# A change to a kernel

A Trainium2 kernel in raw Bass. Each change is traced through the code before it is run; then its result is given, and at the end why.

## The inputs

The reference program's inputs, by name, type and shape:

~~~text
x: float32 [2, 512, 128]
ctx_1024: float32 [2, 77, 128]
L0_attn_w_q: float32 [128, 64]
L0_attn_w_k: float32 [128, 64]
L0_attn_w_v1: float32 [128, 64]
L0_attn_w_v2: float32 [64, 128]
L0_xattn_Wq: float32 [128, 128]
L0_xattn_bq: float32 [128]
L0_xattn_Wk: float32 [128, 128]
L0_xattn_bk: float32 [128]
L0_xattn_Wv: float32 [128, 128]
L0_xattn_bv: float32 [128]
L0_xattn_Wp: float32 [128, 128]
L0_xattn_bp: float32 [128]
L0_ffn_rw1: float32 [128, 128]
L0_ffn_rb1: float32 [128]
L0_ffn_rw2: float32 [128, 8]
L0_ffn_rb2: float32 [8]
L0_ffn_ew1: float32 [8, 128, 256]
L0_ffn_eb1: float32 [8, 256]
L0_ffn_ew2: float32 [8, 256, 128]
L0_ffn_eb2: float32 [8, 128]
~~~

## The kernel

This version passes the check below.

~~~python
import concourse.bass as bass
from concourse import mybir
B, S, D = 2, 512, 128
P = 128
NT = S // P
KD = 64
TC = 77
NH, HD = 16, 8
HG = 4
NG = NH // HG
GR = HG * HD
REPS = 3
QR = REPS * GR
MR = 2 * HG
GK = HG * TC
NC = 3
CR = -(-GK // NC)
CROWS = [min(CR, GK - c * CR) for c in range(NC)]
NE, FH, TOPK = 8, 256, 2
FC = FH // P
NU = NE * FC
EPS = 1e-5
MASKED = -3.0e38
S1_ORDER = ("S00 S01 M00 P10 T00 M01 S10 S02 A00 M10 T01 M02 S11 S03 A01 R00 T10 M11 T02 M03 R01 S12 "
            "A10 A02 T11 M12 T03 R02 S13 R10 A11 A03 M13 R03 T12 N00 N01 R11 A12 N02 X01 T13 R12 L00 A13 R13 L01 "
            "N10 N11 N12 X11 L02")
NS = 3
C_ID, C_CAUSAL, C_HMASK, C_VMASK, C_IOTA = 0, 128, 256, 260, 272
C_PICK = 280
C_END = 288
X_WQ, X_WK, X_WV, X_WP = 0, 384, 768, 896
X_BQ, X_BV, X_BP, X_END = 1024, 1028, 1156, 1284
F_RW1, F_RW2, F_RB1, F_EB1, F_RB2, F_END = 0, 128, 136, 137, 153, 161
def schedule():
    out = []
    def add(b, *steps):
        for step in steps:
            name, _, i = step.partition(":")
            out.append((name, b, int(i or 0)))
    def tile1(k, b, n, what):
        steps = {"S": ("scores1",), "M": ("rowmax1", "exp1"), "T": ("probs_T", "probs_copy"),
                 "A": ("attend1",), "R": ("rowinv", "residual1", "stats1")}[what]
        add(b, *(f"{s}:{n}" for s in steps))
    units = [(b, j) for b in range(B) for j in range(NG)]
    def unit(k, name, i=0, per=1):
        if 0 <= k < len(units):
            b, j = units[k]
            out.append((name, b, per * j + i))
    def slot(k):
        unit(k - 1, "keyscores2", 0, NC)
        unit(k + 1, "scores2", 0, NT)
        unit(k - 1, "exp2", 0, NC)
        unit(k + 1, "rowmax2", 0, NT)
        unit(k - 1, "keyscores2", 1, NC)
        unit(k + 1, "scores2", 1, NT)
        unit(k - 1, "exp2", 1, NC)
        unit(k + 1, "rowmax2", 1, NT)
        unit(k, "maxima_T")
        unit(k, "maxima_row")
        unit(k + 2, "query")
        unit(k + 2, "query_hi")
        unit(k + 1, "scores2", 2, NT)
        unit(k - 1, "keyscores2", 2, NC)
        unit(k + 2, "query_lo")
        unit(k + 1, "rowmax2", 2, NT)
        unit(k - 1, "exp2", 2, NC)
        unit(k + 1, "scores2", 3, NT)
        unit(k + 1, "rowmax2", 3, NT)
        unit(k + 1, "max_split")
    add(0, "norm1:0", "norm1:1", "context_T", "context_copy", "keys", "keys_hi", "values",)
    add(0, "x_T:0", "x_copy:0")
    add(1, "norm1:1")
    add(0, "keys_lo", "value_rows", "project1", "g_copy", "val_copy")
    add(1, "keys", "keys_hi", "keys_lo", "values", "value_rows")
    for what in S1_ORDER.split():
        kind, b, n = what[0], int(what[1]), int(what[2])
        if kind == "P":
            add(b, "x_T:0", "x_copy:0", "project1", "g_copy", "val_copy")
        elif kind == "N":
            add(b, f"norm2:{n}")
        elif kind == "X":
            add(b, "x_T:1", "x_copy:1")
        elif kind == "L":
            slot(n - 2)
        else:
            tile1(0, b, n, kind)
    def attend2(b, *parts):
        add(b, *(f"attend2:{p}" for p in parts))
    for k in range(1, len(units) + 1):
        slot(k)
        if k == 5:
            attend2(0, 0, 1)
        if k == 6:
            attend2(0, 2)
            add(0, "den_copy")
            attend2(0, 3)
        if k == 7:
            attend2(0, 4)
            add(0, "den_T", "den_inverse")
            attend2(0, 5)
            add(0, "num_copy")
    add(0, "den_back", "y_scale")
    attend2(1, 0)
    add(0, "project", "residual2", "norm3:0", "norm3:1", "norm3:2")
    attend2(1, 1, 2)
    add(1, "den_copy")
    attend2(1, 3, 4, 5)
    add(1, "num_copy")
    def finish2(b):
        yield ["den_T", "den_inverse"]
        yield ["den_back", "y_scale"]
        yield ["project", "residual2"]
        for part in range(3):
            yield [f"norm3:{part}"]
    def experts(b):
        yield ["t_T:2", "t_copy:2", "router", "router_silu", "t_lo"]
        yield ["hidden:0", "silu:0", "logits", "top2:0", "tanh"]
        yield ["hidden:1", "silu:1", "top2:1"]
        yield ["hidden:2", "weights_T", "silu:2", "weights_copy", "weights_split"]
        yield ["weight_row:0", "scale:0"]
        for u in range(NU):
            step = []
            if u + 1 < NU:
                if (u + 1) % FC == 0:
                    step.append(f"weight_row:{(u + 1) // FC}")
                step.append(f"scale:{u + 1}")
            if 3 <= u + 2 < NU:
                step += [f"hidden:{u + 2}", f"silu:{u + 2}"]
            step.append(f"expert:{u}")
            yield step
        yield ["y_copy", "finish", "add_rows"]
    first = list(experts(0))
    second = list(finish2(1)) + list(experts(1))
    for n in range(max(len(first), len(second))):
        for b, steps in ((0, first), (1, second)):
            if n < len(steps):
                add(b, *steps[n])
    return out
def uses(steps, kinds):
    count, use = [0] * B, {}
    for step, b, i in steps:
        if step in kinds:
            use[step, b, i] = count[b]
            count[b] += 1
    return use
def decoder_block(nc, x, ctx, consts, self_w, cross_w, bk_row, ffn_w, eb2, ew1, ew2, out):
    f32, f32r, bf16, u32, i32 = (mybir.dt.float32, mybir.dt.float32r, mybir.dt.bfloat16,
                                 mybir.dt.uint32, mybir.dt.int32)
    ALU, ACT, AX = mybir.AluOpType, mybir.ActivationFunctionType, mybir.AxisListType
    def sb(name, shape, dt=f32):
        return nc.alloc_sbuf_tensor(name, shape, dt)
    def sb2(name, shape, dt=f32):
        return [sb(f"{name}{b}", shape, dt) for b in range(B)]
    def sem(name):
        return nc.alloc_semaphore(name)
    def sem2(name):
        return [sem(f"{name}{b}") for b in range(B)]
    def r(ap):
        return ap.bitcast(f32r)
    x_sb = sb2("x_sb", [P, NT, D])
    cst = sb("cst", [P, C_END])
    ident = cst[:, C_ID:C_ID + P]
    ident_b = sb("ident_b", [P, P], bf16)
    causal_b = sb("causal_b", [P, P], bf16)
    selfw = sb("selfw", [KD, 4 * P])
    crossw = sb("crossw", [P, X_END])
    bkrow = sb("bkrow", [1, NG * QR + TC])
    ffnw = sb("ffnw", [P, F_END])
    eb2_sb = sb("eb2_sb", [NE, D])
    ctx_sb = sb("ctx_sb", [TC, B, D])
    w1_sb = sb("w1_sb", [P, NE, FH])
    w2_sb = sb("w2_sb", [P, NE, FC, D])
    w1_hi = sb("w1_hi", [P, NE, FH])
    w1_lo = sb("w1_lo", [P, NE, FH])
    stats = sb("stats", [P, 3, B, NT, 6])
    meanvar = sb("meanvar", [P, 3, B, NT, 2])
    ln_var = sb("ln_var", [P, 3, B, NT])
    ln_half = sb("ln_half", [P, 3, B, NT], i32)
    ln_root = sb("ln_root", [P, 3, 4, B, NT], i32)
    ln_tmp = sb("ln_tmp", [P, 3, 6, B, NT])
    xn = sb2("xn", [P, NT, D])
    a_sb = sb("a_sb", [P, P])
    w12 = sb("w12", [P, P])
    xT = sb2("xT", [P, S])
    gT = sb2("gT", [P, S])
    val = sb2("val", [P, NT, D])
    negmax = sb("negmax", [P, B, NT])
    rowsum = sb("rowsum", [P, B, NT])
    rowinv_sb = sb("rowinv", [P, B, NT])
    prob = [[sb(f"prob{b}_{i}", [P, (i + 1) * P]) for i in range(NT)] for b in range(B)]
    probT = [[sb(f"probT{b}_{i}", [P, (i + 1) * P]) for i in range(NT)] for b in range(B)]
    x1 = sb2("x1", [P, NT, D])
    x1b = sb2("x1b", [P, NT, D])
    ctxT = sb("ctxT", [P, B, HG, TC])
    k_split = sb2("k_split", [QR + MR, NG, TC])
    k_diag = sb2("k_diag", [QR + MR, NG, GK])
    v_rows = sb2("v_rows", [CR, NC, D])
    v_diag = sb2("v_diag", [CR, NC, D])
    ones_diag = sb("ones_diag", [CR, NC, GR])
    q_split = [[sb(f"q_split{b}_{j}", [QR + MR, S]) for j in range(NG)] for b in range(B)]
    max2 = sb("max2", [P, B, NG, NT, HG])
    max2_split = sb("max2_split", [P, B, NG, NT, MR])
    prob2 = [[sb(f"prob2_{b}_{n}", [P, S]) for n in range(NG * NC)] for b in range(B)]
    den_inv = sb("den_inv", [P, B, NT, NH])
    den_sb = [prob[b][NT - 1] for b in range(B)]
    num_sb = [probT[b][NT - 1] for b in range(B)]
    den_inv8, yT = val, gT
    x2 = x1b
    res = x_sb
    tT_hi = sb2("tT_hi", [P, S])
    tT_lo = sb2("tT_lo", [P, S])
    logits = sb("logits", [P, B, NT, NE])
    top8 = sb("top8", [P, B, NT, 8])
    top8_at = sb("top8_at", [P, B, NT, 8], u32)
    top_at = sb("top_at", [P, B, NT, TOPK])
    gap = sb("gap", [P, B, NT])
    gap_tanh = sb("gap_tanh", [P, B, NT])
    w_top = sb("w_top", [P, B, TOPK, NT])
    w_hot = sb("w_hot", [P, B, TOPK, NT, NE])
    w_part = sb("w_part", [P, B, TOPK, NT, NE])
    w_all = sb("w_all", [P, B, NT, NE])
    wT_split = sb2("wT_split", [32 + NE, S])
    pick = sb("pick", [32 + NE, NE])
    tT = [prob2[b][0] for b in range(B)]
    routT = [prob2[b][1] for b in range(B)]
    y_sb = [prob2[b][2] for b in range(B)]
    hid = [prob2[b][3:3 + NS] for b in range(B)]
    hidw = [prob2[b][3 + NS:3 + 2 * NS] for b in range(B)]
    wT = [prob2[b][3 + 2 * NS] for b in range(B)]
    out_sb = x1
    bank = [[nc.alloc_psum_tensor(f"bank{b}_{n}", [P, 512], f32) for n in range(4)] for b in range(B)]
    T, U, V, W = ([bank[b][n] for b in range(B)] for n in range(4))
    d_const, d_self, d_ctx, d_cross, d_bk, d_ffn, d_eb2, d_ew1, d_ew2, d_out = (
        sem(n) for n in ("d_const", "d_self", "d_ctx", "d_cross", "d_bk", "d_ffn", "d_eb2", "d_ew1",
                         "d_ew2", "d_out"))
    d_x = sem2("d_x")
    dve_step, pool_step, mask_ready, aw_mm, aw_ready, ctxT_mm, ctxT_ready, ones_ready, pick_ready, w1_ready = (
        sem(n) for n in ("dve_step", "pool_step", "mask_ready", "aw_mm", "aw_ready", "ctxT_mm",
                         "ctxT_ready", "ones_ready", "pick_ready", "w1_ready"))
    norm_ready, norm_T_mm, norm_T_ready = (sem2(n) for n in ("norm_ready", "norm_T_mm", "norm_T_ready"))
    g_mm, g_ready, v_mm, v_ready = (sem2(n) for n in ("g_mm", "g_ready", "v_mm", "v_ready"))
    k_mm, k_hi, k_lo, k_ready = (sem2(n) for n in ("k_mm", "k_hi", "k_lo", "k_ready"))
    v2_mm, v2_rows, v2_ready = (sem2(n) for n in ("v2_mm", "v2_rows", "v2_ready"))
    s_mm, s_max, p_ready = (sem2(n) for n in ("s_mm", "s_max", "p_ready"))
    pT_mm, pT_ready, o_mm, x1_ready, x1b_ready = (
        sem2(n) for n in ("pT_mm", "pT_ready", "o_mm", "x1_ready", "x1b_ready"))
    inv_ready, stat_ready, aggr_ready = (sem2(n) for n in ("inv_ready", "stat_ready", "aggr_ready"))
    q_mm, q_hi, vw_read = (sem2(n) for n in ("q_mm", "q_hi", "vw_read"))
    s2_mm, m_split, tu_mm, tu_read = (sem2(n) for n in ("s2_mm", "m_split", "tu_mm", "tu_read"))
    den_mm, num_mm, den_ready, num_ready, dT_mm, dinv_ready, rT_mm, yT_ready, wp_mm, x2_ready = (
        sem2(n) for n in ("den_mm", "num_mm", "den_ready", "num_ready", "dT_mm", "dinv_ready", "rT_mm", "yT_ready",
                          "wp_mm", "x2_ready"))
    res_ready, tT_hi_ready, tT_lo_ready, hid_mm, rout_ready, lg_mm, lg_ready, gap_ready, tanh_ready = (
        sem2(n) for n in ("res_ready", "tT_hi_ready", "tT_lo_ready", "hid_mm", "rout_ready", "lg_mm",
                          "lg_ready", "gap_ready", "tanh_ready"))
    w_ready, wT_mm, wT_full, wT_hi, wT_lo = (
        sem2(n) for n in ("w_ready", "wT_mm", "wT_full", "wT_hi", "wT_lo"))
    wb_mm, z_mm, silu_ready, hidw_ready, e_mm, y_ready, yo_mm, out_ready = (
        sem2(n) for n in ("wb_mm", "z_mm", "silu_ready", "hidw_ready", "e_mm", "y_ready", "yo_mm",
                          "out_ready"))
    SCHEDULE = schedule()
    vw_use = uses(SCHEDULE, ("query", "scores2"))
    tu_use = {at: n + 1 for at, n in uses(SCHEDULE, ("maxima_T", "keyscores2")).items()}
    x_rows = x.rearrange("b (t p) d -> p b t d", p=P)
    out_rows = out.rearrange("b (t p) d -> p b t d", p=P)
    with nc.Block() as block:
        @block.sync
        def _(sp):
            sp.dma_start(x_sb[0][:, :, :], x_rows[:, 0]).then_inc(d_x[0], 16)
            sp.dma_start(cst[:, :], consts).then_inc(d_const, 16)
            sp.dma_start(x_sb[1][:, :, :], x_rows[:, 1]).then_inc(d_x[1], 16)
            sp.dma_start(w1_sb[:, :, :], ew1.rearrange("e d h -> d e h")).then_inc(d_ew1, 16)
            sp.dma_start(ffnw[:, :], ffn_w).then_inc(d_ffn, 16)
            sp.dma_start(eb2_sb[:, :], eb2).then_inc(d_eb2, 16)
            for b in range(B):
                sp.wait_ge(out_ready[b], 1)
                sp.dma_start(out_rows[:, b], out_sb[b][:, :, :]).then_inc(d_out, 16)
            sp.wait_ge(d_out, 16 * B)
        @block.gpsimd
        def _(pool):
            g = nc.gpsimd
            steps = [0]
            def link(ins):
                steps[0] += 1
                ins.then_inc(pool_step, 1)
                pool.wait_ge(pool_step, steps[0])
            for b in range(B):
                link(g.memset(k_split[b][QR:QR + MR, :, :], 1.0))
            for b in range(B):
                link(g.memset(wT_split[b][:, :], 0.0))
            pool.wait_ge(d_const, 16)
            g.tensor_copy(ident_b[:, :], ident).then_inc(mask_ready, 1)
            g.tensor_copy(causal_b[:, :], cst[:, C_CAUSAL:C_CAUSAL + P]).then_inc(mask_ready, 1)
            vmask = cst[0:CR, C_VMASK:C_VMASK + NC * HG]
            g.tensor_copy(ones_diag[:, :, :].rearrange("p c (h d) -> p (c h) d", d=HD),
                          vmask.unsqueeze(2).broadcast_to([CR, NC * HG, HD])).then_inc(ones_ready, 1)
            hmask = cst[0:QR + MR, C_HMASK:C_HMASK + HG]
            for b in range(B):
                pool.wait_ge(k_lo[b], 1)
                for j in range(NG):
                    g.tensor_tensor(
                        r(k_diag[b][:, j, :]).rearrange("p (h t) -> p h t", h=HG),
                        k_split[b][:, j, :].unsqueeze(1).broadcast_to([QR + MR, HG, TC]),
                        hmask.unsqueeze(2).broadcast_to([QR + MR, HG, TC]), ALU.mult).then_inc(k_ready[b], 1)
            for b in range(B):
                for c in range(NC):
                    k = CROWS[c]
                    pool.wait_ge(v2_rows[b], c + 1)
                    g.tensor_tensor(
                        v_diag[b][0:k, c, :].rearrange("p (j h d) -> p j h d", j=NG, h=HG),
                        v_rows[b][0:k, c, :].rearrange("p (j h d) -> p j h d", j=NG, h=HG),
                        vmask[0:k, c * HG:(c + 1) * HG].unsqueeze(1).unsqueeze(3)
                        .broadcast_to([k, NG, HG, HD]), ALU.mult).then_inc(v2_ready[b], 1)
            g.tensor_copy(r(pick[:, :]), cst[0:32 + NE, C_PICK:C_PICK + NE]).then_inc(pick_ready, 1)
            pool.wait_ge(d_ew1, 16)
            for e in range(NE):
                link(g.tensor_copy(r(w1_hi[:, e, :]), w1_sb[:, e, :]))
                g.tensor_tensor(r(w1_lo[:, e, :]), w1_sb[:, e, :], w1_hi[:, e, :],
                                ALU.subtract).then_inc(w1_ready, 1)
                if e % 4 == 3:
                    b = e // 4
                    pool.wait_ge(x1_ready[b], NT)
                    g.tensor_tensor(x1b[b][:, :, :], x1[b][:, :, :],
                                    crossw[:, X_BP:X_BP + D].unsqueeze(1).broadcast_to([P, NT, D]),
                                    ALU.add).then_inc(x1b_ready[b], 1)
            for b in range(B):
                pool.wait_ge(norm_ready[b], 3 * NT)
                g.tensor_tensor(res[b][:, :, :], x2[b][:, :, :], xn[b][:, :, :], ALU.add).then_inc(res_ready[b], 1)
        @block.scalar
        def _(act):
            a = nc.scalar
            act.dma_start(selfw[:, :], self_w).then_inc(d_self, 16)
            act.dma_start(ctx_sb[:, :, :], ctx.rearrange("b t d -> t b d")).then_inc(d_ctx, 16)
            act.dma_start(crossw[:, :], cross_w).then_inc(d_cross, 16)
            act.dma_start(bkrow[:, :], bk_row).then_inc(d_bk, 16)
            act.dma_start(w2_sb[:, :, :, :], ew2.rearrange("e (c h) d -> h e c d", h=P)).then_inc(d_ew2, 16)
            act.wait_ge(aw_mm, 1)
            a.activation(a_sb[:, :], T[1][:, 0:P], ACT.Copy, scale=float(KD) ** -0.5).then_inc(aw_ready, 1)
            a.activation(w12[:, :], T[1][:, P:2 * P], ACT.Copy).then_inc(aw_ready, 1)
            def x_copy(b, stage):
                act.wait_ge(norm_T_mm[b], stage + 1)
                a.activation(xT[b][:, :], T[b][:, :], ACT.Copy).then_inc(norm_T_ready[b], 1)
            def context_copy(b, _):
                act.wait_ge(ctxT_mm, 1)
                for n in range(B):
                    a.activation(ctxT[:, n, :, :], W[0][:, n * TC:(n + 1) * TC].unsqueeze(1)
                                 .broadcast_to([P, HG, TC]), ACT.Copy).then_inc(ctxT_ready, 1)
            def g_copy(b, _):
                act.wait_ge(g_mm[b], 1)
                a.activation(gT[b][:, :], T[b][:, :], ACT.Copy).then_inc(g_ready[b], 1)
            def keys_hi(b, _):
                act.wait_ge(k_mm[b], 1)
                a.activation(r(k_split[b][0:QR, :, :]),
                             W[b][0:QR, 0:GK].rearrange("p (j t) -> p j t", j=NG), ACT.Copy).then_inc(k_hi[b], 1)
            def exp1(b, n):
                i = NT - 1 - n
                act.wait_ge(s_max[b], n + 1)
                a.activation(prob[b][i][:, :], (V, U)[n % 2][b][:, 0:(i + 1) * P], ACT.Exp,
                             bias=negmax[:, b, i:i + 1], accum_out=rowsum[:, b, i:i + 1]).then_inc(p_ready[b], 1)
            def probs_copy(b, n):
                i = NT - 1 - n
                act.wait_ge(pT_mm[b], n + 1)
                a.activation(probT[b][i][:, :], W[b][:, 0:(i + 1) * P], ACT.Copy).then_inc(pT_ready[b], 1)
            def query_hi(b, j):
                act.wait_ge(q_mm[b], j + 1)
                a.activation(r(q_split[b][j][0:QR, :]), (V, W)[vw_use["query", b, j] % 2][b][0:QR, :],
                             ACT.Identity, bias=crossw[0:QR, X_BQ + j:X_BQ + j + 1]).then_inc(q_hi[b], 1)
            def maxima_row(b, j):
                n = tu_use["maxima_T", b, j]
                act.wait_ge(tu_mm[b], n)
                a.activation(r(q_split[b][j][QR:QR + MR, :]), (T, U)[n % 2][b][0:MR, :],
                             ACT.Copy).then_inc(tu_read[b], 1)
            def exp2(b, at):
                n, c = tu_use["keyscores2", b, at], at % NC
                act.wait_ge(tu_mm[b], n)
                a.activation(prob2[b][at][0:CROWS[c], :], (T, U)[n % 2][b][0:CROWS[c], :],
                             ACT.Exp, scale=float(HD) ** -0.5).then_inc(tu_read[b], 1)
            def den_copy(b, _):
                act.wait_ge(den_mm[b], 1)
                a.activation(den_sb[b][:, :], W[b][:, :], ACT.Copy).then_inc(den_ready[b], 1)
            def num_copy(b, _):
                act.wait_ge(num_mm[b], 1)
                a.activation(num_sb[b][:, :], V[b][:, :], ACT.Copy).then_inc(num_ready[b], 1)
            def t_copy(b, stage):
                act.wait_ge(norm_T_mm[b], stage + 1)
                a.activation(tT[b][:, :], T[b][:, :], ACT.Copy).then_inc(norm_T_ready[b], 1)
                a.activation(r(tT_hi[b][:, :]), T[b][:, :], ACT.Copy).then_inc(tT_hi_ready[b], 1)
            def router_silu(b, _):
                act.wait_ge(d_ffn, 16)
                act.wait_ge(hid_mm[b], 1)
                a.activation(routT[b][:, :], U[b][:, :], ACT.Silu,
                             bias=ffnw[:, F_RB1:F_RB1 + 1]).then_inc(rout_ready[b], 1)
            def tanh(b, _):
                act.wait_ge(gap_ready[b], 1)
                a.activation(gap_tanh[:, b, :], gap[:, b, :], ACT.Tanh, scale=0.5).then_inc(tanh_ready[b], 1)
            def weights_copy(b, _):
                act.wait_ge(wT_mm[b], 1)
                a.activation(wT[b][0:NE, :], V[b][0:NE, :], ACT.Copy).then_inc(wT_full[b], 1)
            def silu(b, u):
                act.wait_ge(z_mm[b], u + 1)
                if u >= NS:
                    act.wait_ge(hidw_ready[b], u - NS + 1)
                a.activation(hid[b][u % NS][:, :], (T, U)[u % 2][b][:, :], ACT.Silu,
                             bias=ffnw[:, F_EB1 + u:F_EB1 + u + 1]).then_inc(silu_ready[b], 1)
            def y_copy(b, _):
                act.wait_ge(e_mm[b], NU)
                a.activation(y_sb[b][:, :], W[b][:, :], ACT.Copy).then_inc(y_ready[b], 1)
            parts = dict(x_copy=x_copy, context_copy=context_copy, g_copy=g_copy, keys_hi=keys_hi, exp1=exp1,
                         probs_copy=probs_copy, query_hi=query_hi, maxima_row=maxima_row, exp2=exp2,
                         den_copy=den_copy, num_copy=num_copy, t_copy=t_copy, router_silu=router_silu,
                         tanh=tanh, weights_copy=weights_copy, silu=silu, y_copy=y_copy)
            for step, b, i in SCHEDULE:
                if step in parts:
                    parts[step](b, i)
        @block.vector
        def _(dve):
            v = nc.vector
            steps = [0]
            def mark(ins):
                steps[0] += 1
                ins.then_inc(dve_step, 1)
            def link(ins):
                mark(ins)
                dve.wait_ge(dve_step, steps[0])
            def row_stats(stage, b, t, src):
                v.bn_stats(stats[:, stage, b, t, :], src[:, t, :]).then_inc(stat_ready[b], 1)
            def reciprocal_root(stage, b, part):
                var, half, root = ln_var[:, stage, b], ln_half[:, stage, b], ln_root[:, stage, :, b]
                if part == 0:
                    link(v.tensor_scalar(var, meanvar[:, stage, b, :, 1], EPS, None, ALU.add))
                    link(v.tensor_scalar(half, var.bitcast(i32), 1, None, ALU.arith_shift_right))
                    link(v.tensor_scalar(root[:, 0], half, -1.0, float(0x5f3759df), ALU.mult, ALU.add))
                for k in ((0,), (1, 2))[part]:
                    y0, y1 = root[:, k].bitcast(f32), root[:, k + 1].bitcast(f32)
                    h0, h1 = ln_tmp[:, stage, 2 * k, b], ln_tmp[:, stage, 2 * k + 1, b]
                    link(v.scalar_tensor_tensor(h0, y0, -0.5, y0, ALU.mult, ALU.mult))
                    link(v.tensor_tensor(h1, h0, var, ALU.mult))
                    link(v.scalar_tensor_tensor(y1, h1, 1.5, y0, ALU.add, ALU.mult))
            def row_aggregates(stage, b):
                dve.wait_ge(stat_ready[b], NT * (stage + 1))
                for t in range(NT):
                    v.bn_aggr(meanvar[:, stage, b, t, :], stats[:, stage, b, t, :]).then_inc(aggr_ready[b], 1)
                dve.wait_ge(aggr_ready[b], NT * (stage + 1))
            def normalise(stage, b, src):
                if stage > 0:
                    dve.wait_ge(norm_T_mm[b], stage)
                for t in range(NT):
                    v.tensor_scalar(xn[b][:, t, :], src[:, t, :], meanvar[:, stage, b, t, 0:1],
                                    ln_root[:, stage, 3, b, t:t + 1].bitcast(f32), ALU.subtract,
                                    ALU.mult).then_inc(norm_ready[b], 1)
            def norm1(b, part):
                if part == 0:
                    for n in range(B):
                        dve.wait_ge(d_x[n], 16)
                        for t in range(NT):
                            row_stats(0, n, t, x_sb[n])
                    for n in range(B):
                        row_aggregates(0, n)
                    for k in range(2):
                        reciprocal_root(0, slice(0, B), k)
                else:
                    normalise(0, b, x_sb[b])
            def norm2(b, part):
                if part == 0:
                    row_aggregates(1, b)
                if part < 2:
                    reciprocal_root(1, b, part)
                else:
                    normalise(1, b, x1[b])
            def norm3(b, part):
                if part == 0:
                    dve.wait_ge(x2_ready[b], 1)
                    for t in range(NT):
                        row_stats(2, b, t, x2[b])
                    row_aggregates(2, b)
                if part < 2:
                    reciprocal_root(2, b, part)
                else:
                    normalise(2, b, x2[b])
            def val_copy(b, _):
                dve.wait_ge(v_mm[b], 1)
                v.tensor_copy(val[b][:, :, :], U[b][:, :].rearrange("p (t d) -> p t d", d=D)
                              ).then_inc(v_ready[b], 1)
            def keys_lo(b, _):
                dve.wait_ge(k_hi[b], 1)
                v.tensor_tensor(r(k_split[b][2 * GR:QR, :, :]),
                                W[b][2 * GR:QR, 0:GK].rearrange("p (j t) -> p j t", j=NG),
                                k_split[b][2 * GR:QR, :, :], ALU.subtract).then_inc(k_lo[b], 1)
            def value_rows(b, _):
                dve.wait_ge(d_cross, 16)
                dve.wait_ge(v2_mm[b], 1)
                for c in range(NC):
                    k = CROWS[c]
                    v.tensor_tensor(v_rows[b][0:k, c, :], V[b][0:k, c * D:(c + 1) * D],
                                    crossw[0:k, X_BV:X_BV + D], ALU.add).then_inc(v2_rows[b], 1)
            def rowmax1(b, n):
                i = NT - 1 - n
                dve.wait_ge(s_mm[b], n + 1)
                v.tensor_reduce(negmax[:, b, i:i + 1], (V, U)[n % 2][b][:, 0:(i + 1) * P], AX.X, ALU.max,
                                negate=True).then_inc(s_max[b], 1)
            def rowinv(b, n):
                i = NT - 1 - n
                dve.wait_ge(p_ready[b], n + 1)
                v.reciprocal(rowinv_sb[:, b, i:i + 1], rowsum[:, b, i:i + 1]).then_inc(inv_ready[b], 1)
            def residual1(b, n):
                i = NT - 1 - n
                dve.wait_ge(inv_ready[b], n + 1)
                dve.wait_ge(o_mm[b], n + 1)
                v.scalar_tensor_tensor(x1[b][:, i, :], T[b][:, i * P:(i + 1) * P],
                                       rowinv_sb[:, b, i:i + 1], x_sb[b][:, i, :], ALU.mult,
                                       ALU.add).then_inc(x1_ready[b], 1)
            def stats1(b, n):
                dve.wait_ge(x1_ready[b], n + 1)
                row_stats(1, b, NT - 1 - n, x1[b])
            def query_lo(b, j):
                dve.wait_ge(q_hi[b], j + 1)
                v.scalar_tensor_tensor(r(q_split[b][j][GR:2 * GR, :]),
                                       (V, W)[vw_use["query", b, j] % 2][b][GR:2 * GR, :],
                                       crossw[GR:2 * GR, X_BQ + j:X_BQ + j + 1],
                                       q_split[b][j][GR:2 * GR, :], ALU.add, ALU.subtract
                                       ).then_inc(vw_read[b], 1)
            def rowmax2(b, at):
                n, j, i = vw_use["scores2", b, at], at // NT, at % NT
                dve.wait_ge(s2_mm[b], at + 1)
                v.tensor_reduce(max2[:, b, j, i, :],
                                (V, W)[n % 2][b][:, 0:GK].rearrange("p (h t) -> p h t", h=HG), AX.X,
                                ALU.max, negate=True).then_inc(vw_read[b], 1)
            def max_split(b, j):
                dve.wait_ge(vw_read[b], vw_use["scores2", b, NT * j + NT - 1] + 1)
                hi, lo = max2_split[:, b, j, :, 0:HG], max2_split[:, b, j, :, HG:MR]
                link(v.tensor_copy(r(hi), max2[:, b, j, :, :]))
                v.tensor_tensor(r(lo), max2[:, b, j, :, :], hi, ALU.subtract).then_inc(m_split[b], 1)
            def den_inverse(b, _):
                dve.wait_ge(dT_mm[b], 1)
                link(v.reciprocal(den_inv[:, b, :, :],
                                  W[b][:, :].rearrange("p (t h d) -> p t h d", t=NT, d=HD)[:, :, :, 0]))
                v.tensor_copy(den_inv8[b][:, :, :].rearrange("p t (h d) -> p t h d", d=HD),
                              den_inv[:, b, :, :].unsqueeze(3).broadcast_to([P, NT, NH, HD])
                              ).then_inc(dinv_ready[b], 1)
            def y_scale(b, _):
                dve.wait_ge(rT_mm[b], 1)
                dve.wait_ge(num_ready[b], 1)
                v.tensor_tensor(yT[b][:, :], num_sb[b][:, :], W[b][:, :], ALU.mult).then_inc(yT_ready[b], 1)
            def residual2(b, _):
                dve.wait_ge(wp_mm[b], 1)
                dve.wait_ge(x1b_ready[b], 1)
                v.tensor_tensor(x2[b][:, :, :], x1b[b][:, :, :],
                                V[b][:, :].rearrange("p (t d) -> p t d", d=D), ALU.add).then_inc(x2_ready[b], 1)
            def t_lo(b, _):
                dve.wait_ge(tT_hi_ready[b], 1)
                v.tensor_tensor(r(tT_lo[b][:, :]), T[b][:, :], tT_hi[b][:, :],
                                ALU.subtract).then_inc(tT_lo_ready[b], 1)
            def top2(b, part):
                lg = logits[:, b]
                if part == 0:
                    dve.wait_ge(d_ffn, 16)
                    dve.wait_ge(lg_mm[b], 1)
                    link(v.tensor_tensor(lg, V[b][:, 0:NT * NE].rearrange("p (t e) -> p t e", e=NE),
                                         ffnw[:, F_RB2:F_RB2 + NE].unsqueeze(1).broadcast_to([P, NT, NE]),
                                         ALU.add))
                    for t in range(NT):
                        mark(v.max(top8[:, b, t, :], lg[:, t, :]))
                    dve.wait_ge(dve_step, steps[0])
                    v.tensor_tensor(gap[:, b, :], top8[:, b, :, 1], top8[:, b, :, 0],
                                    ALU.subtract).then_inc(gap_ready[b], 1)
                    for t in range(NT):
                        mark(v.max_index(top8_at[:, b, t, :], top8[:, b, t, :], lg[:, t, :]))
                    dve.wait_ge(dve_step, steps[0])
                    mark(v.tensor_copy(top_at[:, b, :, :], top8_at[:, b, :, 0:TOPK]))
                    return
                dve.wait_ge(dve_step, steps[0])
                for k in range(TOPK):
                    mark(v.tensor_tensor(w_hot[:, b, k], cst[:, C_IOTA:C_IOTA + NE].unsqueeze(1)
                                         .broadcast_to([P, NT, NE]),
                                         top_at[:, b, :, k].unsqueeze(2).broadcast_to([P, NT, NE]),
                                         ALU.is_equal))
                dve.wait_ge(tanh_ready[b], 1)
                for k in range(TOPK):
                    mark(v.tensor_scalar(w_top[:, b, k, :], gap_tanh[:, b, :], (-0.5, 0.5)[k], 0.5,
                                         ALU.mult, ALU.add))
                dve.wait_ge(dve_step, steps[0])
                for k in range(TOPK):
                    mark(v.tensor_tensor(w_part[:, b, k], w_hot[:, b, k],
                                         w_top[:, b, k, :].unsqueeze(2).broadcast_to([P, NT, NE]), ALU.mult))
                dve.wait_ge(dve_step, steps[0])
                v.tensor_tensor(w_all[:, b], w_part[:, b, 0], w_part[:, b, 1], ALU.add).then_inc(w_ready[b], 1)
            def weights_split(b, _):
                dve.wait_ge(wT_full[b], 1)
                v.tensor_copy(r(wT_split[b][0:NE, :]), V[b][0:NE, :]).then_inc(wT_hi[b], 1)
                dve.wait_ge(wT_hi[b], 1)
                v.tensor_tensor(r(wT_split[b][32:32 + NE, :]), V[b][0:NE, :], wT_split[b][0:NE, :],
                                ALU.subtract).then_inc(wT_lo[b], 1)
            def scale(b, u):
                dve.wait_ge(silu_ready[b], u + 1)
                dve.wait_ge(wb_mm[b], u // FC + 1)
                if u >= NS:
                    dve.wait_ge(e_mm[b], u - NS + 1)
                v.tensor_tensor(hidw[b][u % NS][:, :], hid[b][u % NS][:, :], V[b][:, :],
                                ALU.mult).then_inc(hidw_ready[b], 1)
            def add_rows(b, _):
                dve.wait_ge(yo_mm[b], 1)
                dve.wait_ge(res_ready[b], 1)
                v.tensor_tensor(out_sb[b][:, :, :], res[b][:, :, :],
                                T[b][:, :].rearrange("p (t d) -> p t d", d=D), ALU.add).then_inc(out_ready[b], 1)
            parts = dict(norm1=norm1, norm2=norm2, norm3=norm3, val_copy=val_copy, keys_lo=keys_lo,
                         value_rows=value_rows, rowmax1=rowmax1, rowinv=rowinv, residual1=residual1,
                         stats1=stats1, query_lo=query_lo, rowmax2=rowmax2, max_split=max_split,
                         den_inverse=den_inverse, y_scale=y_scale, residual2=residual2, t_lo=t_lo,
                         top2=top2, weights_split=weights_split, scale=scale, add_rows=add_rows)
            for step, b, i in SCHEDULE:
                if step in parts:
                    parts[step](b, i)
        @block.tensor
        def _(pe):
            mm, tr = nc.tensor.matmul, nc.tensor.transpose
            def cols(i):
                return slice(i * P, (i + 1) * P)
            pe.wait_ge(d_self, 16)
            mm(T[1][:, 0:P], selfw[:, 0:P], selfw[:, P:2 * P], start=True, stop=True)
            mm(T[1][:, P:2 * P], selfw[:, 2 * P:3 * P], selfw[:, 3 * P:4 * P], start=True,
               stop=True).then_inc(aw_mm, 1)
            pe.wait_ge(d_const, 16)
            def x_T(b, stage):
                if stage == 0 and b == 1:
                    pe.wait_ge(aw_ready, 2)
                if stage == 1:
                    pe.wait_ge(x1_ready[b], NT)
                for t in range(NT):
                    pe.wait_ge(norm_ready[b], NT * stage + t + 1)
                    last = tr(T[b][:, cols(t)], xn[b][:, t, :], ident)
                last.then_inc(norm_T_mm[b], 1)
            def context_T(b, _):
                pe.wait_ge(d_ctx, 16)
                for n in range(B):
                    last = tr(W[0][:, n * TC:(n + 1) * TC], ctx_sb[:, n, :], ident[0:TC, 0:TC])
                last.then_inc(ctxT_mm, 1)
            def project1(b, _):
                pe.wait_ge(aw_ready, 2)
                pe.wait_ge(norm_T_ready[b], 1)
                mm(T[b][:, :], a_sb[:, :], xT[b][:, :], start=True, stop=True).then_inc(g_mm[b], 1)
                for t in range(NT):
                    last = mm(U[b][:, cols(t)], xT[b][:, cols(t)], w12[:, :], start=True, stop=True)
                last.then_inc(v_mm[b], 1)
            def keys(b, _):
                pe.wait_ge(d_cross, 16)
                pe.wait_ge(d_bk, 16)
                pe.wait_ge(ctxT_ready, B)
                for j in range(NG):
                    k_out = W[b][0:QR, j * TC:(j + 1) * TC]
                    mm(k_out, crossw[:, X_WK + j * QR:X_WK + (j + 1) * QR], ctxT[:, b, 0, :], start=True,
                       stop=False)
                    last = mm(k_out, bkrow[0:1, j * QR:(j + 1) * QR], bkrow[0:1, NG * QR:NG * QR + TC],
                              start=False, stop=True)
                last.then_inc(k_mm[b], 1)
            def values(b, _):
                flat = ctxT[:, b, :, :].rearrange("p h t -> p (h t)")
                for c in range(NC):
                    last = mm(V[b][0:CROWS[c], cols(c)], flat[:, c * CR:c * CR + CROWS[c]],
                              crossw[:, X_WV:X_WV + D], start=True, stop=True)
                last.then_inc(v2_mm[b], 1)
            def scores1(b, n):
                i = NT - 1 - n
                if n == 0:
                    pe.wait_ge(mask_ready, 2)
                    pe.wait_ge(g_ready[b], 1)
                    pe.wait_ge(v2_rows[b], NC)
                elif n == 1:
                    pe.wait_ge(v_ready[b], 1)
                else:
                    pe.wait_ge(p_ready[b], n - 1)
                sc = (V, U)[n % 2][b]
                mm(sc[:, 0:(i + 1) * P], gT[b][:, cols(i)], xT[b][:, 0:(i + 1) * P], start=True, stop=False)
                mm(sc[:, cols(i)], ident_b[:, :], causal_b[:, :], start=False, stop=True).then_inc(s_mm[b], 1)
            def probs_T(b, n):
                i = NT - 1 - n
                pe.wait_ge(p_ready[b], n + 1)
                if n > 0:
                    pe.wait_ge(pT_ready[b], n)
                else:
                    pe.wait_ge(k_lo[b], 1)
                for k in range(i + 1):
                    last = tr(W[b][:, cols(k)], prob[b][i][:, cols(k)], ident)
                last.then_inc(pT_mm[b], 1)
            def attend1(b, n):
                i = NT - 1 - n
                if n == 0:
                    pe.wait_ge(g_ready[b], 1)
                else:
                    pe.wait_ge(x1_ready[b], n)
                pe.wait_ge(pT_ready[b], n + 1)
                for k in range(i + 1):
                    last = mm(T[b][:, cols(i)], probT[b][i][:, cols(k)], val[b][:, k, :],
                              start=(k == 0), stop=(k == i))
                last.then_inc(o_mm[b], 1)
            def query(b, j):
                n = vw_use["query", b, j]
                if n >= 2:
                    pe.wait_ge(vw_read[b], n - 1)
                elif n == 0:
                    pe.wait_ge(p_ready[b], NT)
                    pe.wait_ge(norm_T_ready[b], 2)
                else:
                    pe.wait_ge(pT_ready[b], NT)
                mm((V, W)[n % 2][b][0:QR, :], crossw[:, X_WQ + j * QR:X_WQ + (j + 1) * QR], xT[b][:, :],
                   start=True, stop=True).then_inc(q_mm[b], 1)
            def scores2(b, at):
                n, j, i = vw_use["scores2", b, at], at // NT, at % NT
                pe.wait_ge(vw_read[b], vw_use["query", b, j] + 1)
                pe.wait_ge(vw_read[b], n - 1)
                pe.wait_ge(k_ready[b], j + 1)
                mm((V, W)[n % 2][b][:, 0:GK], r(q_split[b][j][0:QR, cols(i)]), r(k_diag[b][0:QR, j, :]),
                   start=True, stop=True).then_inc(s2_mm[b], 1)
            def maxima_T(b, j):
                n = tu_use["maxima_T", b, j]
                pe.wait_ge(m_split[b], j + 1)
                if n >= 3:
                    pe.wait_ge(tu_read[b], n - 2)
                for i in range(NT):
                    last = tr((T, U)[n % 2][b][0:MR, cols(i)], max2_split[:, b, j, i, :], ident)
                last.then_inc(tu_mm[b], 1)
            def keyscores2(b, at):
                n, j, c = tu_use["keyscores2", b, at], at // NC, at % NC
                if n >= 3:
                    pe.wait_ge(tu_read[b], n - 2)
                pe.wait_ge(tu_read[b], tu_use["maxima_T", b, j])
                mm((T, U)[n % 2][b][0:CROWS[c], :], r(k_diag[b][:, j, c * CR:c * CR + CROWS[c]]),
                   r(q_split[b][j][:, :]), start=True, stop=True).then_inc(tu_mm[b], 1)
            def attend2(b, part):
                c, dst = part % NC, (W, V)[part // NC]
                if part == 0:
                    pe.wait_ge(ones_ready, 1)
                    pe.wait_ge(vw_read[b], NG + NG * NT)
                    pe.wait_ge(tu_read[b], NG + NG * NC)
                if part == NC:
                    pe.wait_ge(v2_ready[b], NC)
                k = CROWS[c]
                for j in range(NG):
                    lhsT = v_diag[b][0:k, c, j * GR:(j + 1) * GR] if dst is V else ones_diag[0:k, c, :]
                    last = mm(dst[b][j * GR:(j + 1) * GR, :], lhsT, prob2[b][j * NC + c][0:k, :],
                              start=(c == 0), stop=(c == NC - 1), tile_position=(0, j * GR))
                if c == NC - 1:
                    last.then_inc((den_mm, num_mm)[part // NC][b], 1)
            def den_T(b, _):
                pe.wait_ge(den_ready[b], 1)
                for i in range(NT):
                    last = tr(W[b][:, cols(i)], den_sb[b][:, cols(i)], ident)
                last.then_inc(dT_mm[b], 1)
            def den_back(b, _):
                pe.wait_ge(dinv_ready[b], 1)
                for i in range(NT):
                    last = tr(W[b][:, cols(i)], den_inv8[b][:, i, :], ident)
                last.then_inc(rT_mm[b], 1)
            def project(b, _):
                pe.wait_ge(yT_ready[b], 1)
                for i in range(NT):
                    last = mm(V[b][:, cols(i)], yT[b][:, cols(i)], crossw[:, X_WP:X_WP + D], start=True,
                              stop=True)
                last.then_inc(wp_mm[b], 1)
            def router(b, _):
                pe.wait_ge(d_ffn, 16)
                pe.wait_ge(norm_T_ready[b], 3)
                mm(U[b][:, :], ffnw[:, F_RW1:F_RW1 + P], tT[b][:, :], start=True, stop=True).then_inc(hid_mm[b], 1)
            def logits_(b, _):
                pe.wait_ge(rout_ready[b], 1)
                pe.wait_ge(x2_ready[b], 1)
                for t in range(NT):
                    last = mm(V[b][:, t * NE:(t + 1) * NE], routT[b][:, cols(t)], ffnw[:, F_RW2:F_RW2 + NE],
                              start=True, stop=True)
                last.then_inc(lg_mm[b], 1)
            def weights_T(b, _):
                pe.wait_ge(w_ready[b], 1)
                for t in range(NT):
                    last = tr(V[b][0:NE, cols(t)], w_all[:, b, t, :], ident)
                last.then_inc(wT_mm[b], 1)
            def hidden(b, u):
                e, c = u // FC, u % FC
                h = slice(c * P, (c + 1) * P)
                if u == 0:
                    pe.wait_ge(tT_lo_ready[b], 1)
                elif u == 1:
                    pe.wait_ge(rout_ready[b], 1)
                else:
                    pe.wait_ge(silu_ready[b], u - 1)
                pe.wait_ge(w1_ready, e + 1)
                z = (T, U)[u % 2][b][:, :]
                mm(z, r(w1_hi[:, e, h]), r(tT_hi[b][:, :]), start=True, stop=False)
                mm(z, r(w1_lo[:, e, h]), r(tT_hi[b][:, :]), start=False, stop=False)
                mm(z, r(w1_hi[:, e, h]), r(tT_lo[b][:, :]), start=False, stop=True).then_inc(z_mm[b], 1)
            def weight_row(b, e):
                if e == 0:
                    pe.wait_ge(pick_ready, 1)
                    pe.wait_ge(wT_lo[b], 1)
                    pe.wait_ge(d_eb2, 16)
                    mm(W[b][:, :], eb2_sb[:, :], wT[b][0:NE, :], start=True, stop=False)
                else:
                    pe.wait_ge(hidw_ready[b], FC * e)
                mm(V[b][:, :], r(pick[:, e:e + 1]).broadcast_to([32 + NE, P]), r(wT_split[b][:, :]), start=True,
                   stop=True).then_inc(wb_mm[b], 1)
            def expert(b, u):
                e, c = u // FC, u % FC
                pe.wait_ge(d_ew2, 16)
                pe.wait_ge(hidw_ready[b], u + 1)
                mm(W[b][:, :], w2_sb[:, e, c, :], hidw[b][u % NS][:, :], start=False,
                   stop=(u == NU - 1)).then_inc(e_mm[b], 1)
            def finish(b, _):
                pe.wait_ge(y_ready[b], 1)
                for i in range(NT):
                    last = tr(T[b][:, cols(i)], y_sb[b][:, cols(i)], ident)
                last.then_inc(yo_mm[b], 1)
            parts = dict(x_T=x_T, t_T=x_T, context_T=context_T, project1=project1, keys=keys,
                         values=values, scores1=scores1, probs_T=probs_T, attend1=attend1, query=query,
                         scores2=scores2, maxima_T=maxima_T, keyscores2=keyscores2, attend2=attend2,
                         den_T=den_T, den_back=den_back, project=project, router=router, logits=logits_,
                         weights_T=weights_T, hidden=hidden, weight_row=weight_row, expert=expert,
                         finish=finish)
            for step, b, i in SCHEDULE:
                if step in parts:
                    parts[step](b, i)
def kernel(**inputs):
    import numpy as np
    import concourse.bacc as bacc
    from concourse.bass_utils import run_bass_kernel_spmd
    a = {k: np.ascontiguousarray(v) for k, v in inputs.items()}
    row = np.arange(P)
    causal = np.where(row[None, :] > row[:, None], MASKED, 0.0)
    hrow = np.where(row < QR, (row % GR) // HD, (row - QR) % HG)
    hmask = hrow[:, None] == np.arange(HG)[None, :]
    pair = np.arange(NC)[None, :] * CR + row[:, None]
    vmask = ((pair // TC)[:, :, None] == np.arange(HG)[None, None, :]).reshape(P, NC * HG)
    iota = np.tile(np.arange(NE)[None, :], (P, 1))
    pick = (row % 32)[:, None] == np.arange(NE)[None, :]
    consts = np.concatenate([np.eye(P), causal, hmask, vmask, iota, pick], 1).astype(np.float32)
    def rep(w):
        parts = [w[..., j * GR:(j + 1) * GR] for j in range(NG) for _ in range(REPS)]
        return np.concatenate(parts, -1)
    def across(v):
        return np.tile(v[None, :], (P, 1))
    self_w = np.concatenate([a["L0_attn_w_q"].T, a["L0_attn_w_k"].T, a["L0_attn_w_v1"].T,
                             a["L0_attn_w_v2"]], 1)
    bq = np.concatenate([rep(a["L0_xattn_bq"]).reshape(NG, QR).T, np.zeros((P - QR, NG), np.float32)], 0)
    cross_w = np.concatenate([rep(a["L0_xattn_Wq"].T), rep(a["L0_xattn_Wk"].T), a["L0_xattn_Wv"].T,
                              a["L0_xattn_Wp"].T, bq, across(a["L0_xattn_bv"]), across(a["L0_xattn_bp"])], 1)
    bk_row = np.concatenate([rep(a["L0_xattn_bk"]), np.ones(TC, np.float32)])[None, :]
    ffn_w = np.concatenate([a["L0_ffn_rw1"], a["L0_ffn_rw2"], a["L0_ffn_rb1"][:, None],
                            a["L0_ffn_eb1"].reshape(NU, P).T, across(a["L0_ffn_rb2"])], 1)
    arrays = {"x": a["x"], "ctx": a["ctx_1024"], "consts": consts, "self_w": self_w, "cross_w": cross_w,
              "bk_row": bk_row, "ffn_w": ffn_w, "eb2": a["L0_ffn_eb2"], "ew1": a["L0_ffn_ew1"],
              "ew2": a["L0_ffn_ew2"]}
    arrays = {k: np.ascontiguousarray(v) for k, v in arrays.items()}
    nc = bacc.Bacc("TRN2", target_bir_lowering=False, num_devices=1)
    aps = [nc.dram_tensor(f"in_{k}", v.shape, mybir.dt.float32, kind="ExternalInput").ap()
           for k, v in arrays.items()]
    out = nc.dram_tensor("out", (B, S, D), mybir.dt.float32, kind="ExternalOutput").ap()
    decoder_block(nc, *aps, out)
    result = run_bass_kernel_spmd(nc, [{f"in_{k}": v for k, v in arrays.items()}], core_ids=[0])
    return result.results[0]["out"]
~~~

## The check

Each version is built for the chip and then run in the instruction-level simulator with its race detector on. The run must end, and the outputs must be finite and agree with the reference within bounds. A version can fail by a data race, a semaphore race, a deadlock, NaN or inf, wrong values, a read of memory that it has not written, or a refusal by the build. The simulator fills memory that was never written with NaN and refuses most reads of bytes that still belong to an earlier tile.

## Change 1, to the kernel above

~~~diff
--- before.py
+++ after.py
@@ -21,9 +21,13 @@
 NU = NE * FC
 EPS = 1e-5
 MASKED = -3.0e38
-S1_ORDER = ("S00 S01 M00 P10 T00 M01 S10 S02 A00 M10 T01 M02 S11 S03 A01 R00 T10 M11 T02 M03 R01 S12 "
-            "A10 A02 T11 M12 T03 R02 S13 R10 A11 A03 M13 R03 T12 N00 N01 R11 A12 N02 X01 T13 R12 L00 A13 R13 L01 "
-            "N10 N11 N12 X11 L02")
+S1_ORDER = """S00 S01 M00 P10 M01 T00 A00 S02 T01 R00 M02 S10 A01 S03 R01 T02 M10 M03 A02 S11 T03 T10 R02 M11 A03
+ A10 S12 T11 R03 N00 M12 R10 N01 A11 S13 T12 R11 N02 M13 X01 A12 L00 T13 R12 L01 A13 R13 L02 N10 N11 N12 X11 L03"""
+GROUP_ORDER = "00 01 02 10 03 11 12 13"
+PARTS2 = dict(a=["attend2:0"], b=["attend2:1"], c=["attend2:2", "den_copy"], d=["attend2:3"], e=["attend2:4"],
+              f=["attend2:5", "num_copy"], T=["den_T", "den_inverse"], K=["den_back", "y_scale"],
+              P=["project", "residual2"], N=["norm3:0", "norm3:1"], M=["norm3:2"])
+TAIL_FILL = {6: "a0 b0", 7: "c0 d0 e0 T0", 8: "f0 K0 a1 b1 P0 N0 c1 d1 e1 M0 f1"}
 NS = 3
 C_ID, C_CAUSAL, C_HMASK, C_VMASK, C_IOTA = 0, 128, 256, 260, 272
 C_PICK = 280
@@ -41,37 +45,34 @@
         steps = {"S": ("scores1",), "M": ("rowmax1", "exp1"), "T": ("probs_T", "probs_copy"),
                  "A": ("attend1",), "R": ("rowinv", "residual1", "stats1")}[what]
         add(b, *(f"{s}:{n}" for s in steps))
-    units = [(b, j) for b in range(B) for j in range(NG)]
+    units = [(int(u[0]), int(u[1])) for u in GROUP_ORDER.split()]
     def unit(k, name, i=0, per=1):
         if 0 <= k < len(units):
             b, j = units[k]
             out.append((name, b, per * j + i))
     def slot(k):
-        unit(k - 1, "keyscores2", 0, NC)
-        unit(k + 1, "scores2", 0, NT)
-        unit(k - 1, "exp2", 0, NC)
-        unit(k + 1, "rowmax2", 0, NT)
-        unit(k - 1, "keyscores2", 1, NC)
-        unit(k + 1, "scores2", 1, NT)
-        unit(k - 1, "exp2", 1, NC)
-        unit(k + 1, "rowmax2", 1, NT)
+        def scores(i):
+            unit(k + 1, "scores2", i, NT)
+            unit(k + 1, "rowmax2", i, NT)
+        def probs(c):
+            unit(k - 1, "keyscores2", c, NC)
+            unit(k - 1, "exp2", c, NC)
+        probs(0)
+        scores(0)
+        probs(1)
         unit(k, "maxima_T")
         unit(k, "maxima_row")
-        unit(k + 2, "query")
-        unit(k + 2, "query_hi")
-        unit(k + 1, "scores2", 2, NT)
-        unit(k - 1, "keyscores2", 2, NC)
-        unit(k + 2, "query_lo")
-        unit(k + 1, "rowmax2", 2, NT)
-        unit(k - 1, "exp2", 2, NC)
-        unit(k + 1, "scores2", 3, NT)
-        unit(k + 1, "rowmax2", 3, NT)
+        scores(1)
+        scores(2)
+        probs(2)
+        scores(3)
         unit(k + 1, "max_split")
-    add(0, "norm1:0", "norm1:1", "context_T", "context_copy", "keys", "keys_hi", "values",)
-    add(0, "x_T:0", "x_copy:0")
-    add(1, "norm1:1")
-    add(0, "keys_lo", "value_rows", "project1", "g_copy", "val_copy")
-    add(1, "keys", "keys_hi", "keys_lo", "values", "value_rows")
+        for name in ("query", "query_hi", "query_lo"):
+            unit(k + 3, name)
+    add(0, "norm1:0", "norm1:1", "context_T", "context_copy", "keys", "keys_hi", "values")
+    add(1, "norm1:1", "keys", "keys_hi")
+    add(0, "x_T:0", "x_copy:0", "keys_lo", "value_rows", "project1", "g_copy", "val_copy")
+    add(1, "keys_lo", "values", "value_rows")
     for what in S1_ORDER.split():
         kind, b, n = what[0], int(what[1]), int(what[2])
         if kind == "P":
@@ -81,31 +82,13 @@
         elif kind == "X":
             add(b, "x_T:1", "x_copy:1")
         elif kind == "L":
-            slot(n - 2)
+            slot(n - 3)
         else:
             tile1(0, b, n, kind)
-    def attend2(b, *parts):
-        add(b, *(f"attend2:{p}" for p in parts))
     for k in range(1, len(units) + 1):
         slot(k)
-        if k == 5:
-            attend2(0, 0, 1)
-        if k == 6:
-            attend2(0, 2)
-            add(0, "den_copy")
-            attend2(0, 3)
-        if k == 7:
-            attend2(0, 4)
-            add(0, "den_T", "den_inverse")
-            attend2(0, 5)
-            add(0, "num_copy")
-    add(0, "den_back", "y_scale")
-    attend2(1, 0)
-    add(0, "project", "residual2", "norm3:0", "norm3:1", "norm3:2")
-    attend2(1, 1, 2)
-    add(1, "den_copy")
-    attend2(1, 3, 4, 5)
-    add(1, "num_copy")
+        for step in TAIL_FILL.get(k, "").split():
+            add(int(step[-1]), *PARTS2[step[:-1]])
     def finish2(b):
         yield ["den_T", "den_inverse"]
         yield ["den_back", "y_scale"]
@@ -269,6 +252,7 @@
             sp.dma_start(x_sb[0][:, :, :], x_rows[:, 0]).then_inc(d_x[0], 16)
             sp.dma_start(cst[:, :], consts).then_inc(d_const, 16)
             sp.dma_start(x_sb[1][:, :, :], x_rows[:, 1]).then_inc(d_x[1], 16)
+            sp.dma_start(bkrow[:, :], bk_row).then_inc(d_bk, 16)
             sp.dma_start(w1_sb[:, :, :], ew1.rearrange("e d h -> d e h")).then_inc(d_ew1, 16)
             sp.dma_start(ffnw[:, :], ffn_w).then_inc(d_ffn, 16)
             sp.dma_start(eb2_sb[:, :], eb2).then_inc(d_eb2, 16)
@@ -332,7 +316,6 @@
             act.dma_start(selfw[:, :], self_w).then_inc(d_self, 16)
             act.dma_start(ctx_sb[:, :, :], ctx.rearrange("b t d -> t b d")).then_inc(d_ctx, 16)
             act.dma_start(crossw[:, :], cross_w).then_inc(d_cross, 16)
-            act.dma_start(bkrow[:, :], bk_row).then_inc(d_bk, 16)
             act.dma_start(w2_sb[:, :, :, :], ew2.rearrange("e (c h) d -> h e c d", h=P)).then_inc(d_ew2, 16)
             act.wait_ge(aw_mm, 1)
             a.activation(a_sb[:, :], T[1][:, 0:P], ACT.Copy, scale=float(KD) ** -0.5).then_inc(aw_ready, 1)
~~~

### Trace

1. Hunks in order.
 - `S1_ORDER` is reordered; `GROUP_ORDER`, `PARTS2`, `TAIL_FILL` are new. They fix the order on PE, ACT and DVE over T, U, V, W.
 - `units` follows `GROUP_ORDER`. `slot` puts `maxima_T` after `probs(1)` and takes `query` from `k + 3` instead of `k + 2`, moving `vw_use`/`tu_use`.
 - The prelude moves batch 1's `norm1:1`, `keys`, `keys_hi` earlier.
 - `L` runs `slot(n - 3)`.
 - The `attend2` tail comes from `TAIL_FILL`.
 - The `bkrow` DMA moves from the ACT queue to SP, semaphore `d_bk`.

2. `bkrow`: its only reader is `keys`, after `pe.wait_ge(d_bk, 16)`. One DMA increments `d_bk`, by 16. The issuing queue changes and the wait stays; SP issues it with no wait in front. Closed.

3. Prelude banks. `context_T` writes W[0]; `keys(0)` overwrites it after `pe.wait_ge(ctxT_ready, B)`, two ACT reads. `keys(1)` is the first writer of W[1], and `values(1)` of V[1]. Could the early batch 1 steps block a queue? ACT's `keys_hi(1)` precedes `x_copy(0)`, and PE issues `keys(1)` before `x_T(0)`, so it is served. DVE's `norm1:1` for b=1 has stage 0 and no PE wait; `norm1:0` has already aggregated both batches. No cycle here.

4. Self-attention on PE: S00 S01 P10 T00 A00 S02 T01 S10 A01 S03 T02 A02 S11 T03 T10 A03 A10 S12 T11 A11 S13 T12 X01 A12 L00 T13 L01 A13 L02 X11 L03. First trip: A00 now follows T00 directly. It needs `pT_ready[0]` 1, from T00's copy on ACT behind M00, P10 and M01. M01 needs only S01, and P10's copies need PE's P10, all earlier. Does A00 read `val[0]` early? S01 waits `v_ready[0]` 1 in front of it on PE. For batch 1, S11 (with `v_ready[1]`) precedes A10 as well.

5. Middle trip: A01 waits `x1_ready[0]` 1 from R00 and `pT_ready[0]` 2. DVE runs M00, P10, M01, R00, M02, R01, M10, M03, R02, M11, R03. R00 needs A00; M02 needs S02; R01 needs A01; M10 and M03 need S10 and S03. Each PE step is issued earlier and depends on none of the later DVE steps. ACT runs M02, T02, M10, M03, T03, T10, M11; T02's copy needs PE's T02, whose input is exp M02. T03 needs `p_ready[0]` 4, from M03. These finish.

6. Last trips: DVE has R03 N00 M12 R10 N01 R11 N02 M13, query_lo00, R12, query_lo01, R13, L02, N10 N11 N12. N00 needs `stat_ready[0]` 8: four increments from stage 0 and four from the R steps. A13 needs `x1_ready[1]` 3 from R12, which waits behind query_lo00; that depends on PE's L00 and ACT's `query_hi`, both earlier than T13. N10 comes after R13, so `stat_ready[1]` is 8. X11 needs N12, and L02 on PE needs only rowmax2 steps placed before N10. No cycle is found.

7. Bank reuse in that phase. `scores1` for n of 2 or more keeps `p_ready` n-1; `probs_T` keeps `pT_ready` n or `k_lo`; `attend1` keeps `x1_ready` n. They count by n, and n still rises per batch, so the counts match. X01 overwrites T[0] after `x1_ready[0]` 4.

8. V/W uses in batch 0: query00 n=0 (V), query01 n=1 (W), scores00 2..5, query02 6, scores01 7..10, scores02 11..14, query03 15, scores03 16..19. The total is 20, matching `NG + NG * NT`. Use n waits for `vw_read` n-1, exactly when use n-2 was read. DVE's `query_lo` and `rowmax2` follow the same order and are the only incrementers. query01 waits `pT_ready[0]` 4 for W.

9. Batch 1: query10 n=0 (L03), scores10 n=1..4 (slot 2), query11 5, query12 6, scores11 7..10, query13 11, scores12 12..15, scores13 16..19. Here W's first use, n=1, is a `scores2`, whose wait `n - 1` is 0. Who then protects W[1] from the last `probs_copy`? A13 on PE already waited `pT_ready[1]` 4, before L03. V[1] is covered by query10's `p_ready[1]` 4. The suspicion closes. query12 waits `vw_read` 5, the read of scores10's n=4 use. Each score's own query is covered by `vw_use["query", b, j] + 1`: scores11 needs 6 and later waits reach further.

10. T/U uses, batch 0: maxima00 1 (U), keyscores00 2 (T) and 3, maxima01 4, key00 c2 5, keys01 6 and 7, maxima02 8, keys01 9, keys02 10..12, maxima03 13, keys03 14..16. Batch 1: maxima10 1, keys10 2..4, maxima11 5, keys11 6 and 7, maxima12 8, keys11 9, keys12 10 and 11, maxima13 12, keys12 13, keys13 14..16. Uses 1 and 2 carry no bank wait. U's earlier reader exp1 is covered by the first query's `p_ready` 4, and T's reader `x_copy` by its `norm_T_ready` 2. From 3 on, `tu_read` n-2 holds. ACT issues `maxima_row` and `exp2` in the same order as the writes.

11. Operands of `keyscores2`: the maxima rows are covered by `tu_use["maxima_T", b, j]`; the query rows and `k_diag` by the waits in that unit's `scores2`, one slot or more earlier on PE. `maxima_T(k)` needs `max_split(k)`, at the end of slot k-1. `s2_mm`, `q_mm`, `m_split` count j in rising order; `GROUP_ORDER` keeps each batch ascending.

12. Tail. After slot 6, attend2:0 of batch 0 needs `vw_read` 20 (slot 3) and `tu_read` 16 (slot 5). c0 closes the W group, and `den_T` overwrites W after `den_ready`. `project` overwrites V[0] after `yT_ready`, which follows `num_ready`. a1 stands after slot 8, where batch 1's 12th and last exp2 is queued. `norm3:2` (M0) precedes experts(0), and `num_copy` of batch 1 precedes `finish2(1)`. Each part a to f appears once per batch; T0, K0, P0, N0, M0 once. The W[1] groups interleave with each other, each in its own quadrant, and otherwise only with matmuls in other banks, so no zero region, which the Trainium skill's PSUM page puts at one bank by the written quadrants, is cleared early. `tT`, `routT` reuse `prob2[0]` only after PE has passed attend2.

13. Sizes and arithmetic are untouched; what changes is order, the banks that `vw_use`/`tu_use` pick, and the queue of the `bkrow` DMA. The riskiest access is `scores2` n=1 into W[1], closed by A13's `pe.wait_ge(pT_ready[b], n + 1)` on the same queue. No fault was found; the forecast is a pass.

Verdict before the run: it passes the check (chance of passing: 93 in 100).

### Result

The version passed the check.

## Why change 1 passed

A near version deadlocked:

~~~text
DeadlockException: Deadlock detected!
simulate(): machine quiescent with 30 timeline(s) still parked — deadlock:
  core 0 I-1241: parked on SemWait { wait: SyncWait { sync_type: semaphore, id: 127, ant_name: Some("norm_T_ready1"), wait_mode: sem_ge_imm, wait_value: Some(2), wait_reg: None }, receive_overhead_ns: 29 }
  core 0 I-131: parked on SemWait { wait: SyncWait { sync_type: semaphore, id: 122, ant_name: Some("norm_ready0"), wait_mode: sem_ge_imm, wait_value: Some(12), wait_reg: None }, receive_overhead_ns: 35 }
[cut]
~~~

From that version to this one:

~~~diff
--- before.py
+++ after.py
@@ -23,5 +23,5 @@
 MASKED = -3.0e38
 S1_ORDER = """S00 S01 M00 P10 M01 T00 A00 S02 T01 R00 M02 S10 A01 S03 R01 T02 M10 M03 A02 S11 T03 T10 R02 M11 A03
- A10 S12 T11 R03 N00 M12 R10 N01 A11 S13 T12 R11 N02 M13 X01 A12 L00 T13 R12 L01 A13 R13 L02 N10 L03 N11 N12 X11"""
+ A10 S12 T11 R03 N00 M12 R10 N01 A11 S13 T12 R11 N02 M13 X01 A12 L00 T13 R12 L01 A13 R13 L02 N10 N11 N12 X11 L03"""
 GROUP_ORDER = "00 01 02 10 03 11 12 13"
 PARTS2 = dict(a=["attend2:0"], b=["attend2:1"], c=["attend2:2", "den_copy"], d=["attend2:3"], e=["attend2:4"],
~~~

`slot(k)` now issues `query` for unit `k + 3`. "L" runs `slot(n - 3)`, so L03 is slot 0 and its query is `units[3]`, "10": batch 1, group 0, use n=0. There PE runs `pe.wait_ge(norm_T_ready[b], 2)`. The second increment of `norm_T_ready[1]` comes from `x_copy` in X11, after PE's `x_T` there, whose input comes from N12. PE and DVE execute their waits in program order, so X11 and N12 must precede L03.

The passing order ends "N10 N11 N12 X11 L03", so everything query "10" needs is already issued.

The near version had "N10 L03 N11 N12 X11". PE would park in that query with X11's transposes behind it on the same queue. DVE would also hold N11 and N12 behind `query_lo`, which waits on `q_hi`. The message shows I-1241 parked on `norm_T_ready1` at 2, a value that only `query` at use 0 waits for, so it is this PE query. I-131 on `norm_ready0` at 12 is likely Pool's `3 * NT` wait, a bystander. The rule comes from the code, and the message names the semaphore. The changed string is the only difference, and the cycle holds on every schedule.

On a chip. No chip run of this version is shown, and a pass in the simulator leaves that open.

The trace in hindsight. The forecast was right. Steps 4, 6 and 9 carried it on deadlock: PE ends "X11 L03", "X11 needs N12", and query10 is placed in L03. The trace never tested the tightest dependency, L03's query10 on X11 through `norm_T_ready[1]` at 2; step 10 cites that wait only as protection of bank T.

Step 6 is false in "L02 on PE needs only rowmax2 steps": query02, use 6, waits `vw_read` 5, which is two `query_lo` reads and three `rowmax2` reads, and L02's `scores2` steps also wait `k_ready`. The `query_lo` steps also precede N10.

The bank suspicion of step 9 on W[1] is settled for the simulator by the pass.

To carry over. When a software pipeline's lookahead grows, as with `query` moving from `k + 2` to `k + 3`, work out which batch each early slot reaches and check that its producers precede it on every in-order queue involved.
